# A change to a kernel

A Trainium2 kernel in raw Bass. Each change is traced through the code before it is run; then its result is given, and at the end why.

## The inputs

The reference program's inputs, by name, type and shape:

~~~text
x: float32 [4096, 512]
adj: float32 [4096, 4096]
L0_gnn_Wq: float32 [512, 512]
L0_gnn_bq: float32 [512]
L0_gnn_Wk: float32 [512, 512]
L0_gnn_bk: float32 [512]
L0_gnn_Wv: float32 [512, 512]
L0_gnn_bv: float32 [512]
L1_gnn_W1: float32 [512, 128]
L1_gnn_b1: float32 [128]
L1_gnn_W2: float32 [128, 512]
L1_gnn_b2: float32 [512]
~~~

## The kernel

This version passes the check below. Parts that the changes do not touch are left out, as marked.

~~~python
import math
from contextlib import ExitStack
import concourse.bass as bass
from concourse import mybir
F32 = mybir.dt.float32
F16 = mybir.dt.float16
BF16 = mybir.dt.bfloat16
U32 = mybir.dt.uint32
ALU = mybir.AluOpType
ACT = mybir.ActivationFunctionType
AX = mybir.AxisListType.X
ALL_MAX = bass.bass_isa.ReduceOp.max
P = 128
N, D, F = 4096, 512, 128
KD = D // P
NT = N // P
BANK = 512
XG = 4
IW = 256
IT = IW // P
NI = N // IW
NB = N // IW
NS = NI * NB
RING = 20
LAG = NB + 2
EXP_LAG = LAG - 1
STAGE = 3
ADJ_RING = 2
U_BANKS = 2 * IT
EPS = 1e-5
TOP = 2.0 ** 13
TINY = 2.0 ** -40
EXP_BITS = 0x7F800000
LOGIT = 0.5 / math.sqrt(D)
P_UP = 2.0 ** 12
X1_UP = 2.0 ** 10
Y_DOWN = 2.0 ** -18
X1_RING = 8
Y_FIRST = NS + 1
CW = 2 * IW
NC = N // CW
UNITS = NC * NB
UNIT = 2 * IT * IW
RAW_RING = 6
SLOTS = 33
Z_RING = 2
O_RING = 4
TW = CW // P
ORDER = [list(range(NC)), list(range(NC))[::-1]]
EARLY = 14
Y_LAST = (5, 9)
OUT_AT = 1
O_AT = (3, 6, 9, 12)
def unit_plan():
    units, loads, slot_of = [], [], {}
    free = [(0, slot) for slot in range(SLOTS)]
    for conv in range(2):
        for k, ic in enumerate(ORDER[conv]):
            for b in range(NB):
                n = len(units)
                load = None
                if conv == 0 or (ic, b) not in slot_of:
                    after, slot_of[ic, b] = free.pop(0)
                    load = len(loads)
                    loads.append((ic, b, slot_of[ic, b], after))
                units.append((conv, k, ic, b, load))
                if conv or n < UNITS - SLOTS:
                    free.append((n + 1, slot_of.pop((ic, b))))
    split_at = [[] for _ in units]
    for conv, first, end, start in ((0, EARLY, UNITS, 0), (1, UNITS, len(loads), 2)):
        for load in range(first, end):
            split_at[UNITS * conv + start + (load - first) * (UNITS - 1 - start) // (end - first)].append(load)
    own = {u[4]: n for n, u in enumerate(units)}
    for n, ls in enumerate(split_at):
        assert all(loads[l][3] <= n and own[l] >= n for l in ls)
    return units, loads, split_at
def gnn_program(nc, x, adj, wq, bq, wk, bk, wv, bv, w1, b1, w2, b2, out, x1_dram, g_dram, at_dram):
    with ExitStack() as ctx:
        def sb(name, shape, dt):
            return ctx.enter_context(nc.sbuf_tensor(name, shape, dt))
        def sem(name):
            return ctx.enter_context(nc.semaphore(name))
# ... lines 83 to 91 left out
        den = sb("den", [P, BANK], F32)
# ... lines 93 to 102 left out
        b1_c = sb("b1_c", [P, 1], F32)
# ... lines 104 to 106 left out
        mv = sb("mv", [P, IT, 2], F32)
        veps = sb("veps", [P, IT], F32)
        rstd = sb("rstd", [P, IT], F32)
        h_max = sb("h_max", [P, NC], F32)
        names = ["m0", "m1", "m2", "m3", "st_m", "st_wv", "st_w1", "st_gb", "mx_m", "mx_wv", "mx_w1", "mx_gb",
                 "e_m", "e_wv", "e_w1", "s_m", "s_wv", "s_w1", "mx_bv", "st_x", "mx_x", "e_x", "s_x", "k_g", "k_v",
                 "bound", "e_v", "s_v", "e_g", "s_g", "k_gs", "k_u", "k_l", "c0", "t0", "t1", "st_a", "mx_a",
                 "e_a", "s_a", "inv_h", "e_h", "s_h", "inv_z", "minus_half"]
        sc = sb("sc", [P, len(names)], F32)
        col = {name: sc[:, i:i + 1] for i, name in enumerate(names)}
        def cols(first, last):
            return sc[:, names.index(first):names.index(last) + 1]
        def flat(ap):
            return ap.rearrange("p a b -> p (a b)")
        def xt_block(part, k, tile, width=P):
            return xT[:, part, k * N + tile * P:k * N + tile * P + width]
        xt_tiles = [xT[:, part, :].rearrange("p (k n) -> p k n", k=KD) for part in range(2)]
# ... lines 124 to 137 left out
        hT = xt_f32[:, 0:N]
# ... lines 139 to 145 left out
        split = [flat(gT[:, :, :])[:, 2 * UNIT * i:2 * UNIT * (i + 1)] for i in range(2)]
# ... lines 147 to 151 left out
        split = [a.rearrange("p (two n) -> p two n", two=2) for a in split]
        assert len(split) == SLOTS
        h_hl = y_hl
        ht_place = [hT[:, D * i:D * (i + 1)] for i in range(8)]
        z_f, o_row, w2_s, b2_row = ht_place[0:2], ht_place[2:6], ht_place[6], ht_place[7]
        x1_res = [rest[:, D * i:D * (i + 1)] for i in range(O_RING)]
        bank = [ctx.enter_context(nc.psum_tensor(f"bank{i}", [P, BANK], F32)) for i in range(8)]
# ... lines 159 to 162 left out
        acc_bank = bank[4:6]
        ht_bank = bank[0:3]
        o_bank = [bank[6], bank[7], bank[3]]
        d_small, d_wq, d_wk, d_wv, d_w1, d_late, d_x1 = (
            sem(s) for s in ("d_small", "d_wq", "d_wk", "d_wv", "d_w1", "d_late", "d_x1"))
# ... lines 168 to 175 left out
        d_res = [sem(f"d_res{i}") for i in range(O_RING)]
        d_out = [sem(f"d_out{i}") for i in range(O_RING)]
        p_pre, p_xt, p_v, p_g, p_at, p_qk, p_mt, p_mr, p_pv, p_den, p_x1t, p_y, p_unit, p_ht, p_o = (
            sem("p_" + s) for s in "pre xt v g at qk mt mr pv den x1t y unit ht o".split())
        a_pre, a_xt, a_v, a_gf, a_g, a_at, a_exp, a_p, a_mr, a_w1, a_x1t, a_y, a_unit, a_h, a_ht, a_z = (
            sem("a_" + s) for s in "pre xt v gf g at exp p mr w1 x1t y unit h ht z".split())
        v_st, v_sc, v_sx, v_pre, v_xt, v_c, v_vf, v_v, v_g, v_add, v_run, v_fold, v_diag, v_sub, v_p, v_abs = (
            sem("v_" + s) for s in "st sc sx pre xt c vf v g add run fold diag sub p abs".split())
        v_r, v_var, v_x1, v_w1, v_x1t, v_y, v_sa, v_scales, v_unit, v_h, v_ht, v_or, v_ovar, v_o, v_chain = (
            sem("v_" + s) for s in "r var x1 w1 x1t y sa scales unit h ht or ovar o chain".split())
        g_id, g_ar, g_den, g_rstd, g_res, g_orstd = (sem("g_" + s) for s in "id ar den rstd res orstd".split())
        units, loads, split_at = unit_plan()
        block = ctx.enter_context(nc.Block())
        @block.sync
        def _(sp):
            sp.dma_start(bq_c[:, :], bq.rearrange("(p k) -> p k", k=KD)).then_inc(d_small, 16)
            sp.dma_start(bk_c[:, :], bk.rearrange("(p k) -> p k", k=KD)).then_inc(d_small, 16)
            sp.dma_start(b1_c[:, :], b1.rearrange("(p o) -> p o", o=1)).then_inc(d_small, 16)
            sp.dma_start(wq_raw, wq.rearrange("(p k) d -> p k d", k=KD)).then_inc(d_wq, 16)
            sp.dma_start(wk_raw, wk.rearrange("(p k) d -> p k d", k=KD)).then_inc(d_wk, 16)
            sp.dma_start(bv_row, bv.rearrange("(o d) -> o d", o=1).broadcast_to([P, D])).then_inc(d_small, 16)
            sp.dma_start(w1_stat, w1.rearrange("(p k) f -> p (k f)", k=KD)).then_inc(d_small, 16)
            sp.dma_start(wv_raw, wv.rearrange("(k p) d -> p k d", p=P)).then_inc(d_wv, 16)
# ... lines 199 to 201 left out
            def load_adj(q):
                i, b = divmod(2 * q, NB)
                sp.dma_start(adj_in[:, q % ADJ_RING, :, :],
                             adj[IW * i:IW * (i + 1), IW * b:IW * (b + 2)].rearrange("(t p) c -> p t c", p=P)
                             ).then_inc(d_adj[q % ADJ_RING], 16)
            def load_gt(i):
                sp.dma_start(gT[:, i % 2, :], g_dram[i]).then_inc(d_gt[i % 2], 16)
# ... lines 209 to 230 left out
            def load_raw(l):
                ic, b = loads[l][:2]
                if l >= RAW_RING:
                    sp.wait_ge(a_unit, l - RAW_RING + 1)
                    sp.wait_ge(v_unit, l - RAW_RING + 1)
                sp.dma_start(raw[l % RAW_RING].rearrange("p (i c) -> p i c", i=2),
                             at_dram.rearrange("(c i b) p n -> c b p i n", i=2, b=NB)[ic, b]
                             ).then_inc(d_raw[l % RAW_RING], 16)
            def load_x1(t):
                if t >= X1_RING:
                    sp.wait_ge(p_x1t, t - X1_RING + 1)
                sp.dma_start(x1_in[t % X1_RING], x1_dram[P * t:P * (t + 1), :]).then_inc(d_x1in[t % X1_RING], 16)
            x1_loads = 0
            for s in range(NS + LAG + 4):
# ... lines 245 to 273 left out
                if s > Y_FIRST:
                    for _ in range(2):
                        if x1_loads < NT - 2 and (x1_loads < NT - 4 or s >= NS + 7):
                            load_x1(x1_loads)
                            x1_loads += 1
            sp.wait_ge(v_x1, NI)
            sp.dma_start(x1_chunks[NI - 1], xr[:, :, :]).then_inc(d_x1, 16)
            for l in range(RAW_RING + EARLY, len(loads)):
                if l == UNITS + RAW_RING + NC:
                    sp.wait_ge(p_ht, NC)
                    sp.dma_start(w2_s, w2[:, :]).then_inc(d_late, 16)
                    sp.dma_start(b2_row, b2.rearrange("(o d) -> o d", o=1).broadcast_to([P, D])).then_inc(d_late, 16)
                load_raw(l)
        @block.tensor
        def _(pe):
            def product(dst, pairs):
                for i, (ah, al, bh, bl) in enumerate(pairs):
                    pe.matmul(dst, ah, bh, start=(i == 0), stop=False)
                    pe.matmul(dst, ah, bl, start=False, stop=False)
                    last = pe.matmul(dst, al, bh, start=False, stop=(i == len(pairs) - 1))
                return last
            def accumulate(dst, pairs):
                for i, (a, b) in enumerate(pairs):
                    last = pe.matmul(dst, a, b, start=(i == 0), stop=(i == len(pairs) - 1))
                return last
# ... lines 299 to 322 left out
            def x_transpose(t):
                pe.wait_ge(d_x[t // XG], 16)
                if t >= 2:
                    pe.wait_ge(a_xt, t - 1)
                    pe.wait_ge(v_xt, t - 1)
                for k in range(KD):
                    last = pe.transpose(xt_bank[t % 2][:, P * k:P * (k + 1)], xv[:, t, P * k:P * (k + 1)], ident[:, :])
                last.then_inc(p_xt, 1)
# ... lines 331 to 353 left out
            def adj_transpose(s):
                q = s // 2
                pe.wait_ge(d_adj[q % ADJ_RING], 16 * (q // ADJ_RING + 1))
                if s >= 1:
                    pe.wait_ge(a_at, s)
                for jj in range(IT):
                    for t in range(IT):
                        c = IW * (s % 2) + P * jj
                        last = pe.transpose(a_bank[:, IW * jj + P * t:IW * jj + P * (t + 1)],
                                            adj_in[:, q % ADJ_RING, t, c:c + P], ident[:, :])
                last.then_inc(p_at, 1)
            def logits(s):
                i, b = divmod(s, NB)
                if b == 0:
                    pe.wait_ge(d_gt[i % 2], 16 * (i // 2 + 1))
                if s >= 2:
                    pe.wait_ge(v_add, s - 1)
                g = gT[:, i % 2, :].rearrange("p (two k n) -> p two k n", two=2, k=KD)
                for jj in range(IT):
                    last = product(s_bank[s % 2][:, IW * jj:IW * (jj + 1)],
                                   [(xt_block(0, k, IT * b + jj), xt_block(1, k, IT * b + jj), g[:, 0, k, :], g[:, 1, k, :])
                                    for k in range(KD)])
                last.then_inc(p_qk, 1)
            def max_transpose(i):
                pe.wait_ge(v_fold, i + 1)
                if i >= 2:
                    pe.wait_ge(v_r, IT * (i - 1))
                for t in range(IT):
                    last = pe.transpose(misc[:, P * t:P * (t + 1)], fold[:, P * t:P * (t + 1)], ident[:, :])
                last.then_inc(p_mt, 1)
            def max_to_row(i):
                pe.wait_ge(v_diag, i + 1)
                pe.matmul(misc[:, 0:IW], ones[:, :], fold[:, :], start=True, stop=True).then_inc(p_mr, 1)
# ... lines 387 to 406 left out
            def denominators(i):
                pe.wait_ge(g_den, NB * (i + 1))
                pe.wait_ge(a_mr, min(i + 2, NI))
                for t in range(IT):
                    last = accumulate(misc[:, t:t + 1], [(den[:, IW * jj + P * t:IW * jj + P * (t + 1)], ones[:, 0:1])
                                                         for jj in range(IT)])
                last.then_inc(p_den, 1)
# ... lines 414 to 460 left out
                    denominators(j - 2)
            def h_transpose(g):
                pe.wait_ge(v_h, g + 1)
                if g >= 3:
                    pe.wait_ge(a_ht, g - 2)
                    pe.wait_ge(v_ht, g - 2)
                for i in range(TW):
                    last = pe.transpose(ht_bank[g % 3][:, P * i:P * (i + 1)],
                                        hT[:, CW * g + P * i:CW * g + P * (i + 1)], ident[:, :])
                last.then_inc(p_ht, 1)
            def o_rows(n):
                k, i = divmod(n, TW)
                if i == 0:
                    pe.wait_ge(a_z, k + 1)
                if n >= 3:
                    pe.wait_ge(v_or, n - 2)
                pe.matmul(o_bank[n % 3][:, :], z_f[k % Z_RING][:, P * i:P * (i + 1)], w2_s, start=True, stop=True).then_inc(p_o, 1)
            pe.wait_ge(a_y, NT // 2 - 1)
            pe.wait_ge(v_y, NT // 2 - 1)
            pe.wait_ge(v_r, NT - IT)
            unit_split = {(ic, b): split[slot] for ic, b, slot, _ in loads[:UNITS]}
            for conv, k, ic, b, load in units:
# ... lines 483 to 487 left out
                if n == 0:
# ... lines 489 to 493 left out
                    if b == NB - 1:
                        pe.wait_ge(a_y, NT // 2)
                        pe.wait_ge(v_y, NT // 2)
                if b == 0 and 2 <= n <= NC + 1:
                    pe.wait_ge(a_h, n - 1)
                if b == 0 and n > NC + 1:
                    pe.wait_ge(a_z, n - NC - 1)
                if conv == 1 and k == 0 and b == 0:
                    for g in range(3):
                        h_transpose(g)
                if conv == 1 and k == 0 and b % 2 == 0:
                    if b // 2 + 3 < NC:
                        h_transpose(b // 2 + 3)
                    pe.wait_ge(a_ht, b // 2 + 1)
                    pe.wait_ge(v_ht, b // 2 + 1)
                dst = acc_bank[n % 2][:, :].rearrange("p (i c) -> p i c", i=2)
                rhs = [unit_split[ic, b][:, part, :].rearrange("p (i j c) -> p i j c", i=2, j=IT) for part in range(2)]
                lhs = (y_hl, h_hl)[conv]
                for jj in range(IT):
# ... lines 513 to 515 left out
                    pe.matmul(dst, wh, rl, start=False, stop=False)
                    last = pe.matmul(dst, wl, rh, start=False, stop=(b == NB - 1 and jj == IT - 1))
                last.then_inc(p_unit, 1)
                if conv == 1 and k >= 1 and b in O_AT:
                    if k == 1 and b == O_AT[0]:
                        pe.wait_ge(d_late, 32)
                        pe.wait_ge(v_r, NT)
                    o_rows(TW * (k - 1) + O_AT.index(b))
            for n in range(NT - TW, NT):
                o_rows(n)
        @block.scalar
        def _(act):
# ... lines 528 to 534 left out
            def xt_hi(t):
                act.wait_ge(p_xt, t + 1)
                act.activation(xt_tiles[0][:, :, P * t:P * (t + 1)], xt_bank[t % 2][:, :].rearrange("p (k n) -> p k n", k=KD),
                               ACT.Identity, scale=col["s_x"]).then_inc(a_xt, 1)
# ... lines 539 to 566 left out
            def x1_hi(t):
                act.wait_ge(p_x1t, t + 1)
                if t >= 2:
                    act.wait_ge(p_y, t // 2)
                act.activation(x1T[t % 2][:, 0, :], bank[t % 2][:, :], ACT.Copy, scale=X1_UP).then_inc(a_x1t, 1)
            def y_hi(n):
                act.wait_ge(p_y, n + 1)
                act.activation(y_hl[:, 0, 2 * n:2 * n + 2, :], a_bank[:, 0:2 * F].rearrange("p (t f) -> p t f", f=F),
                               ACT.Copy, scale=Y_DOWN).then_inc(a_y, 1)
            def h_out(n):
                act.wait_ge(p_unit, NB * (n + 1))
                act.activation(hT[:, CW * n:CW * (n + 1)], acc_bank[n % 2][:, :], ACT.Relu, bias=b1_c[:, :],
                               scale=col["inv_h"]).then_inc(a_h, 1)
            def z_out(n):
                act.wait_ge(p_unit, NB * (NC + n + 1))
                if n >= Z_RING:
                    act.wait_ge(p_o, TW * (n - Z_RING + 1))
                act.activation(z_f[n % Z_RING], acc_bank[n % 2][:, :], ACT.Copy, scale=col["inv_z"]).then_inc(a_z, 1)
            def unit_hi(load):
                _, _, slot, after = loads[load]
                if load == 0:
                    act.wait_ge(v_sa, 1)
                act.wait_ge(d_raw[load % RAW_RING], 16 * (load // RAW_RING + 1))
                if 4 <= load < 4 + RING // 2:
                    last = NS - RING + 2 * (load - 4) + 2
# ... lines 592 to 601 left out
            for s in range(NS + LAG):
                if s < NS:
# ... lines 604 to 607 left out
                    elif s == 0:
                        act.wait_ge(v_g, NT // XG * KD)
                        act.wait_ge(v_c, NT)
                    act.activation(stage[:, s % STAGE, :], a_bank[:, :], ACT.Copy).then_inc(a_at, 1)
                e = s - EXP_LAG
                if 0 <= e < NS:
                    act.wait_ge(v_sub, e + 1)
                    p = ring[:, e % RING, :]
                    act.activation(p, p, ACT.Exp, scale=2.0).then_inc(a_exp, 1)
                    if e >= 2:
                        act.wait_ge(p_pv, e - 1)
                    act.wait_ge(a_exp, e + 1)
                    act.activation(pT[:, e % 2, 0, :], p, ACT.Copy, scale=P_UP).then_inc(a_p, 1)
                j, b = divmod(s, NB)
                if b == 0 and 1 <= j <= NI:
                    act.wait_ge(p_mr, j)
                    if j >= 2:
                        act.wait_ge(v_sub, NB * (j - 1))
                    act.activation(max_row[:, :], misc[:, 0:IW], ACT.Copy).then_inc(a_mr, 1)
                if s == NS:
                    act.wait_ge(d_w1, 16)
                    act.activation(w1_hl[:, 0, :, :].rearrange("p k f -> p (k f)"), w1_raw, ACT.Identity,
                                   scale=col["s_w1"]).then_inc(a_w1, 1)
                y = s - Y_FIRST
                if 0 < y < NT // 2:
                    y_hi(y - 1)
                if 0 <= y < NT // 2 - 1:
                    x1_hi(2 * y)
                    x1_hi(2 * y + 1)
                if s >= NS + LAG - EARLY:
                    unit_hi(s - (NS + LAG - EARLY))
            for n, (conv, k, ic, b, _) in enumerate(units):
# ... lines 640 to 645 left out
                    y_hi(NT // 2 - 1)
                if conv == 1 and k == 0 and b == 0:
                    h_out(NC - 1)
                    for g in range(NC):
                        act.wait_ge(p_ht, g + 1)
                        act.activation(h_hl[:, 0, TW * g:TW * (g + 1), :], ht_bank[g % 3][:, :].rearrange("p (t f) -> p t f", f=F),
                                       ACT.Copy).then_inc(a_ht, 1)
                elif b == OUT_AT and k >= 1:
                    (h_out, z_out)[conv](k - 1)
            z_out(NC - 1)
        @block.vector
        def _(dve):
            chained = [0]
            def link(ins):
                chained[0] += 1
                ins.then_inc(v_chain, 1)
                dve.wait_ge(v_chain, chained[0])
            def abs_max(dst, src):
                return dve.tensor_reduce(dst, src, AX, ALU.max, apply_absolute_value=True)
            def power(dst, src):
                link(dve.tensor_scalar(dst, src, TINY, None, ALU.max))
                link(dve.tensor_scalar(dst.bitcast(U32), dst.bitcast(U32), EXP_BITS, None, ALU.bitwise_and))
            def scale_of(dst, power_of):
                link(dve.reciprocal(dst, power_of))
                link(dve.tensor_scalar(dst, dst, TOP, None, ALU.mult))
            def minus_hi(dst, src, scale, hi):
                return dve.scalar_tensor_tensor(dst, src, scale, hi, ALU.mult, ALU.subtract)
            def group_max(i):
                dve.wait_ge(d_x[i], 16)
                link(abs_max(x_max[:, i:i + 1], flat(xv[:, XG * i:XG * (i + 1), :])))
# ... lines 676 to 726 left out
            def xt_lo(t):
                dve.wait_ge(a_xt, t + 1)
                minus_hi(xt_tiles[1][:, :, P * t:P * (t + 1)], xt_bank[t % 2][:, :].rearrange("p (k n) -> p k n", k=KD),
                         col["s_x"], xt_tiles[0][:, :, P * t:P * (t + 1)]).then_inc(v_xt, 1)
            def g_lo(n):
                dve.wait_ge(a_g, n + 1)
                hi, lo = (g_out[n // KD % 2][:, part, n % KD, :] for part in range(2))
                dve.tensor_tensor(lo, g_row[n % 2], hi, ALU.subtract).then_inc(v_g, 1)
# ... lines 735 to 740 left out
                dve.tensor_tensor_reduce(unused, xv[:, t, :], c_row, 1.0, 0.0, ALU.mult, ALU.add, col["t0"]).then_inc(v_c, 1)
                dve.wait_ge(v_c, t + 1)
                link(dve.tensor_scalar(c_all[:, t:t + 1], col["t0"], col["c0"], LOGIT, ALU.add, ALU.mult))
# ... lines 744 to 755 left out
            def halves(ap):
                return ap.rearrange("p (j i) -> p j i", j=IT)
            def subtract_max(e):
                if e % NB == 0:
                    dve.wait_ge(a_mr, e // NB + 1)
                    dve.wait_ge(v_run, e + NB)
                p = ring[:, e % RING, :]
                dve.tensor_tensor(halves(p), halves(p), max_row[:, :].unsqueeze(1).broadcast_to([P, IT, IW]),
                                  ALU.subtract).then_inc(v_sub, 1)
            def add_adj(s):
                dve.wait_ge(p_qk, s + 1)
                dve.wait_ge(a_at, s + 1)
                if s >= RING:
                    dve.wait_ge(a_p, s - RING + 1)
                    dve.wait_ge(v_p, s - RING + 1)
                    dve.wait_ge(g_den, s - RING + 1)
                elif s == 0:
                    for i in range(2):
                        dve.wait_ge(d_gout[i], 32 * (NT // XG // 2))
                dve.scalar_tensor_tensor(ring[:, s % RING, :], s_bank[s % 2][:, :], col["k_l"], stage[:, s % STAGE, :],
                                         ALU.mult, ALU.add).then_inc(v_add, 1)
            def running_max(s):
                dve.wait_ge(v_add, s + 1)
                b = s % NB
                if b >= 2:
                    dve.wait_ge(v_run, s)
                if b == 0:
                    return
                before = ring[:, (s - 1) % RING, :] if b == 1 else run_max[:, :]
                dve.tensor_tensor(run_max[:, :], before, ring[:, s % RING, :], ALU.max).then_inc(v_run, 1 + (b == 1))
            def fold_max(i):
                dve.wait_ge(v_run, NB * (i + 1))
                if i >= 1:
                    dve.wait_ge(p_mr, i)
                dve.tensor_tensor(fold[:, :], run_max[:, 0:IW], run_max[:, IW:2 * IW], ALU.max).then_inc(v_fold, 1)
            def max_diagonals(i):
                dve.wait_ge(p_mt, i + 1)
                link(dve.tensor_reduce(q_max[:, :], misc[:, 0:IW].rearrange("p (t n) -> p t n", t=IT), AX, ALU.max))
                c = c_all[:, IT * i:IT * (i + 1)]
                link(dve.tensor_tensor(q_max[:, :], q_max[:, :], c, ALU.add))
                link(dve.tensor_tensor(q_max[:, :], q_max[:, :], c, ALU.subtract))
                for t in range(IT):
                    last = dve.tensor_scalar(fold[:, P * t:P * (t + 1)], ident[:, :], q_max[:, t:t + 1], None, ALU.mult)
                    if t < IT - 1:
                        link(last)
                last.then_inc(v_diag, 1)
            def p_lo(e):
                dve.wait_ge(a_p, e + 1)
                minus_hi(pT[:, e % 2, 1, :], ring[:, e % RING, :], P_UP, pT[:, e % 2, 0, :]).then_inc(v_p, 1)
            def adj_maximum(s):
                i, b = divmod(s, NB)
                abs_max(adj_max[:, b:b + 1], stage[:, s % STAGE, :]).then_inc(v_abs, 1)
                if b == NB - 1:
                    dve.wait_ge(v_abs, s + 1)
                    link(dve.tensor_reduce(adj_all[:, i:i + 1], adj_max[:, :], AX, ALU.max))
# ... lines 811 to 825 left out
            def normalise(i):
                dve.wait_ge(g_rstd, i + 1)
                for t in range(IT):
                    ins = dve.tensor_scalar(xr[:, t, :], xr[:, t, :], mv[:, t, 0:1], rstd[:, t:t + 1], ALU.subtract, ALU.mult)
                ins.then_inc(v_x1, 1)
            def x1_lo(t):
                dve.wait_ge(a_x1t, t + 1)
                minus_hi(x1T[t % 2][:, 1, :], bank[t % 2][:, :], X1_UP, x1T[t % 2][:, 0, :]).then_inc(v_x1t, 1)
            def y_lo(n):
                dve.wait_ge(a_y, n + 1)
                minus_hi(y_hl[:, 1, 2 * n:2 * n + 2, :].rearrange("p t f -> p (t f)"), a_bank[:, 0:2 * F], Y_DOWN,
                         y_hl[:, 0, 2 * n:2 * n + 2, :].rearrange("p t f -> p (t f)")).then_inc(v_y, 1)
            def unit_lo(load):
                slot = loads[load][2]
                dve.wait_ge(a_unit, load + 1)
                minus_hi(split[slot][:, 1, :], raw[load % RAW_RING], col["s_a"], split[slot][:, 0, :]).then_inc(v_unit, 1)
            for s in range(NS + LAG + 4):
# ... lines 843 to 852 left out
                        fold_max(j)
                elif s == NS:
                    max_diagonals(j - 1)
                if 0 <= e < NS:
                    p_lo(e)
                if s < NS:
                    adj_maximum(s)
# ... lines 860 to 863 left out
                if s == NS:
                    dve.tensor_reduce(col["st_a"], adj_all[:, :], AX, ALU.max).then_inc(v_st, 1)
                    dve.wait_ge(a_w1, 1)
                    minus_hi(w1_hl[:, 1, :, :].rearrange("p k f -> p (k f)"), w1_raw, col["s_w1"],
                             w1_hl[:, 0, :, :].rearrange("p k f -> p (k f)")).then_inc(v_w1, 1)
                if s == NS + 4:
                    dve.wait_ge(g_ar, 3)
                    power(col["e_a"], col["mx_a"])
                    scale_of(col["s_a"], col["e_a"])
                    dve.tensor_scalar(col["inv_h"], col["e_a"], col["e_w1"], 1 / (TOP * TOP * X1_UP * Y_DOWN),
                                      ALU.mult, ALU.mult).then_inc(v_sa, 1)
                y = s - Y_FIRST
                if 0 < y < NT // 2:
                    y_lo(y - 1)
                if 0 <= y < NT // 2 - 1:
                    x1_lo(2 * y)
                    x1_lo(2 * y + 1)
                if NS + LAG - EARLY <= s < NS + LAG:
                    unit_lo(s - (NS + LAG - EARLY))
            def o_stats(n):
                o = o_row[n % O_RING]
                dve.wait_ge(p_o, n + 1)
                dve.wait_ge(g_res, n + 1)
                if n >= O_RING:
                    dve.wait_ge(d_out[n % O_RING], 16 * (n // O_RING))
                dve.tensor_tensor(o, o_bank[n % 3][:, :], x1_res[n % O_RING], ALU.add).then_inc(v_or, 1)
                dve.wait_ge(v_or, n + 1)
                link(dve.bn_stats(bn[:, :], o))
                link(dve.bn_aggr(mv[:, n % 2, :], bn[:, :]))
                dve.tensor_scalar(veps[:, n % 2:n % 2 + 1], mv[:, n % 2, 1:2], EPS, None, ALU.add).then_inc(v_ovar, 1)
            def o_normalise(n):
                dve.wait_ge(g_orstd, n + 1)
                o = o_row[n % O_RING]
                dve.tensor_scalar(o, o, mv[:, n % 2, 0:1], rstd[:, n % 2:n % 2 + 1], ALU.subtract, ALU.mult).then_inc(v_o, 1)
            def h_maximum(n):
                dve.wait_ge(a_h, n + 1)
                link(abs_max(h_max[:, n:n + 1], hT[:, CW * n:CW * (n + 1)]))
            for n, (conv, k, ic, b, _) in enumerate(units):
                for load in split_at[n]:
                    unit_lo(load)
# ... lines 904 to 909 left out
                    h_maximum(k - 1)
                if conv == 1 and k == 0 and b == 0:
                    h_maximum(NC - 1)
                    link(dve.tensor_reduce(col["t0"], h_max[:, :], AX, ALU.max))
                    power(col["e_h"], col["t0"])
                    scale_of(col["s_h"], col["e_h"])
                    link(dve.tensor_scalar(col["inv_z"], col["e_h"], col["e_a"], 1 / TOP ** 2, ALU.mult, ALU.mult))
                    for g in range(NC):
                        dve.tensor_scalar(hT[:, CW * g:CW * (g + 1)], hT[:, CW * g:CW * (g + 1)], col["s_h"], None,
                                          ALU.mult).then_inc(v_h, 1)
                    for g in range(NC):
                        dve.wait_ge(a_ht, g + 1)
                        minus_hi(h_hl[:, 1, TW * g:TW * (g + 1), :].rearrange("p t f -> p (t f)"), ht_bank[g % 3][:, :], 1.0,
                                 h_hl[:, 0, TW * g:TW * (g + 1), :].rearrange("p t f -> p (t f)")).then_inc(v_ht, 1)
                if conv == 1 and k >= 1:
                    if b - 1 in O_AT:
                        o_stats(TW * (k - 1) + O_AT.index(b - 1))
                    if b - 2 in O_AT:
                        o_normalise(TW * (k - 1) + O_AT.index(b - 2))
            for n in range(NT - TW, NT):
                o_stats(n)
                o_normalise(n)
        @block.gpsimd
        def _(pool):
            pool.memset(ident[:, :], 0.0).then_inc(g_id, 1)
            pool.memset(ones[:, :], 1.0)
            pool.memset(col["minus_half"], -0.5)
            pool.wait_ge(g_id, 1)
            pool.affine_select(out=ident[:, :], in_=ident[:, :], compare_op=ALU.not_equal, fill=1.0, base=0,
                               pattern=[[-1, P]], channel_multiplier=1).then_inc(g_id, 1)
            pool.wait_ge(v_st, 5)
            pool.partition_all_reduce(cols("mx_m", "mx_gb"), cols("st_m", "st_gb"), P, ALL_MAX).then_inc(g_ar, 1)
            pool.wait_ge(v_st, 6)
            pool.partition_all_reduce(col["mx_x"], col["st_x"], P, ALL_MAX).then_inc(g_ar, 1)
            for s in range(NS + LAG + 4):
                e = s - EXP_LAG
                if 0 <= e < NS:
                    i, b = divmod(e, NB)
                    pool.wait_ge(a_exp, e + 1)
                    if b == 0 and i >= 1:
                        pool.wait_ge(p_den, i)
                    if b == 0:
                        pool.tensor_copy(den[:, :], ring[:, e % RING, :]).then_inc(g_den, 1)
                    else:
                        pool.wait_ge(g_den, e)
                        pool.tensor_tensor(den[:, :], den[:, :], ring[:, e % RING, :], ALU.add).then_inc(g_den, 1)
                if s % NB == 1 + IT and s // NB >= 2:
                    i = s // NB - 2
                    pool.wait_ge(v_var, i + 1)
                    for t in range(IT):
                        last = pool.tensor_tensor(rstd[:, t:t + 1], veps[:, t:t + 1], col["minus_half"], ALU.pow)
                    last.then_inc(g_rstd, 1)
                if s == NS + 1:
                    pool.wait_ge(v_st, 7)
                    pool.partition_all_reduce(col["mx_a"], col["st_a"], P, ALL_MAX).then_inc(g_ar, 1)
            def tile_of(n):
                return TW * ORDER[1][n // TW] + n % TW
            def load_residual(n):
                t = tile_of(n)
                pool.dma_start(x1_res[n % O_RING], x1_dram[P * t:P * (t + 1), :]).then_inc(d_res[n % O_RING], 16)
            pool.wait_ge(d_x1, 16 * NI)
            pool.wait_ge(p_y, NT // 2)
            for n in range(O_RING):
                load_residual(n)
            pool.wait_ge(d_late, 32)
            for n in range(NT + 1):
                if n < NT:
                    pool.wait_ge(d_res[n % O_RING], 16 * (n // O_RING + 1))
                    pool.tensor_tensor(x1_res[n % O_RING], x1_res[n % O_RING], b2_row, ALU.add).then_inc(g_res, 1)
                    pool.wait_ge(v_ovar, n + 1)
                    pool.tensor_tensor(rstd[:, n % 2:n % 2 + 1], veps[:, n % 2:n % 2 + 1], col["minus_half"],
                                       ALU.pow).then_inc(g_orstd, 1)
                if n >= 1:
                    t = tile_of(n - 1)
                    pool.wait_ge(v_o, n)
                    pool.dma_start(out[P * t:P * (t + 1), :], o_row[(n - 1) % O_RING]).then_inc(d_out[(n - 1) % O_RING], 16)
                    if n - 1 + O_RING < NT:
                        load_residual(n - 1 + O_RING)
            for i in range(O_RING):
                pool.wait_ge(d_out[i], 16 * (NT // O_RING))
_INPUTS = ["x", "adj", "L0_gnn_Wq", "L0_gnn_bq", "L0_gnn_Wk", "L0_gnn_bk", "L0_gnn_Wv", "L0_gnn_bv",
           "L1_gnn_W1", "L1_gnn_b1", "L1_gnn_W2", "L1_gnn_b2"]
def kernel(**inputs):
    import numpy as np
    import concourse.bacc as bacc
    from concourse.bass_utils import run_bass_kernel_spmd
    nc = bacc.Bacc("TRN2", target_bir_lowering=False, num_devices=1)
    arrays = {f"in_{name}": np.ascontiguousarray(inputs[name]) for name in _INPUTS}
    args = [nc.dram_tensor(name, a.shape, mybir.dt.from_np(a.dtype), kind="ExternalInput").ap() for name, a in arrays.items()]
    out = nc.dram_tensor("out", (N, D), F32, kind="ExternalOutput").ap()
    x1_dram = nc.dram_tensor("x1_dram", (N, D), F32, kind="Internal").ap()
    g_dram = nc.dram_tensor("g_dram", (NI, P, 2 * KD * IW), F16, kind="Internal").ap()
    at_dram = nc.dram_tensor("at_dram", (NS, P, BANK), F32, kind="Internal").ap()
    gnn_program(nc, *args, out, x1_dram, g_dram, at_dram)
    return run_bass_kernel_spmd(nc, [arrays], core_ids=[0]).results[0]["out"]
~~~

## The check

Each version is built for the chip and then run in the instruction-level simulator with its race detector on. The run must end, and the outputs must be finite and agree with the reference within bounds. A version can fail by a data race, a semaphore race, a deadlock, NaN or inf, wrong values, a read of memory that it has not written, or a refusal by the build. The simulator fills memory that was never written with NaN and refuses most reads of bytes that still belong to an earlier tile.

## Change 1, to the kernel above

~~~diff
--- before.py
+++ after.py
@@ -44,6 +44,7 @@
 RAW_RING = 6
 SLOTS = 33
 Z_RING = 2
+H_BANKS = 3
 O_RING = 4
 TW = CW // P
 ORDER = [list(range(NC)), list(range(NC))[::-1]]
@@ -108,10 +109,12 @@
         veps = sb("veps", [P, IT], F32)
         rstd = sb("rstd", [P, IT], F32)
         h_max = sb("h_max", [P, NC], F32)
+        shift = sb("shift", [P, 2], F32)
+        minus_mean = sb("minus_mean", [P, 2], F32)
         names = ["m0", "m1", "m2", "m3", "st_m", "st_wv", "st_w1", "st_gb", "mx_m", "mx_wv", "mx_w1", "mx_gb",
                  "e_m", "e_wv", "e_w1", "s_m", "s_wv", "s_w1", "mx_bv", "st_x", "mx_x", "e_x", "s_x", "k_g", "k_v",
                  "bound", "e_v", "s_v", "e_g", "s_g", "k_gs", "k_u", "k_l", "c0", "t0", "t1", "st_a", "mx_a",
-                 "e_a", "s_a", "inv_h", "e_h", "s_h", "inv_z", "minus_half"]
+                 "e_a", "s_a", "inv_h", "e_h", "s_h", "inv_z", "minus_half", "minus_one"]
         sc = sb("sc", [P, len(names)], F32)
         col = {name: sc[:, i:i + 1] for i, name in enumerate(names)}
         def cols(first, last):
@@ -177,13 +180,13 @@
         d_out = [sem(f"d_out{i}") for i in range(O_RING)]
         p_pre, p_xt, p_v, p_g, p_at, p_qk, p_mt, p_mr, p_pv, p_den, p_x1t, p_y, p_unit, p_ht, p_o = (
             sem("p_" + s) for s in "pre xt v g at qk mt mr pv den x1t y unit ht o".split())
-        a_pre, a_xt, a_v, a_gf, a_g, a_at, a_exp, a_p, a_mr, a_w1, a_x1t, a_y, a_unit, a_h, a_ht, a_z = (
-            sem("a_" + s) for s in "pre xt v gf g at exp p mr w1 x1t y unit h ht z".split())
+        a_pre, a_xt, a_v, a_gf, a_g, a_at, a_exp, a_p, a_mr, a_w1, a_x1t, a_y, a_unit, a_h, a_ht, a_z, a_o = (
+            sem("a_" + s) for s in "pre xt v gf g at exp p mr w1 x1t y unit h ht z o".split())
         v_st, v_sc, v_sx, v_pre, v_xt, v_c, v_vf, v_v, v_g, v_add, v_run, v_fold, v_diag, v_sub, v_p, v_abs = (
             sem("v_" + s) for s in "st sc sx pre xt c vf v g add run fold diag sub p abs".split())
-        v_r, v_var, v_x1, v_w1, v_x1t, v_y, v_sa, v_scales, v_unit, v_h, v_ht, v_or, v_ovar, v_o, v_chain = (
-            sem("v_" + s) for s in "r var x1 w1 x1t y sa scales unit h ht or ovar o chain".split())
-        g_id, g_ar, g_den, g_rstd, g_res, g_orstd = (sem("g_" + s) for s in "id ar den rstd res orstd".split())
+        v_r, v_var, v_x1, v_w1, v_x1t, v_y, v_sa, v_scales, v_unit, v_hmax, v_h, v_ht, v_or, v_ovar, v_chain = (
+            sem("v_" + s) for s in "r var x1 w1 x1t y sa scales unit hmax h ht or ovar chain".split())
+        g_id, g_ar, g_den, g_rstd, g_res, g_norm, g_orstd = (sem("g_" + s) for s in "id ar den rstd res norm orstd".split())
         units, loads, split_at = unit_plan()
         block = ctx.enter_context(nc.Block())
         @block.sync
@@ -278,12 +281,35 @@
                             x1_loads += 1
             sp.wait_ge(v_x1, NI)
             sp.dma_start(x1_chunks[NI - 1], xr[:, :, :]).then_inc(d_x1, 16)
-            for l in range(RAW_RING + EARLY, len(loads)):
-                if l == UNITS + RAW_RING + NC:
-                    sp.wait_ge(p_ht, NC)
-                    sp.dma_start(w2_s, w2[:, :]).then_inc(d_late, 16)
-                    sp.dma_start(b2_row, b2.rearrange("(o d) -> o d", o=1).broadcast_to([P, D])).then_inc(d_late, 16)
-                load_raw(l)
+            def rows_of(n):
+                t = TW * ORDER[1][n // TW] + n % TW
+                return slice(P * t, P * (t + 1))
+            def load_residual(n):
+                sp.dma_start(x1_res[n % O_RING], x1_dram[rows_of(n), :]).then_inc(d_res[n % O_RING], 16)
+            def store_output(n):
+                sp.wait_ge(a_o, n + 1)
+                sp.dma_start(out[rows_of(n), :], o_row[n % O_RING]).then_inc(d_out[n % O_RING], 16)
+                if n + O_RING < NT:
+                    load_residual(n + O_RING)
+            for n, (conv, k, ic, b, _) in enumerate(units):
+                for load in split_at[n]:
+                    if load == UNITS + NC:
+                        sp.wait_ge(p_ht, NC)
+                        sp.dma_start(w2_s, w2[:, :]).then_inc(d_late, 16)
+                        sp.dma_start(b2_row, b2.rearrange("(o d) -> o d", o=1).broadcast_to([P, D])).then_inc(d_late, 16)
+                    if load + RAW_RING < len(loads):
+                        load_raw(load + RAW_RING)
+                if n == UNITS:
+                    sp.wait_ge(d_x1, 16 * NI)
+                    sp.wait_ge(p_y, NT // 2)
+                    for tile in range(O_RING):
+                        load_residual(tile)
+                if conv == 1 and k >= 1 and b - 3 in O_AT:
+                    store_output(TW * (k - 1) + O_AT.index(b - 3))
+            for n in range(NT - TW, NT):
+                store_output(n)
+            for i in range(O_RING):
+                sp.wait_ge(d_out[i], 16 * (NT // O_RING))
         @block.tensor
         def _(pe):
             def product(dst, pairs):
@@ -461,11 +487,11 @@
                     denominators(j - 2)
             def h_transpose(g):
                 pe.wait_ge(v_h, g + 1)
-                if g >= 3:
-                    pe.wait_ge(a_ht, g - 2)
-                    pe.wait_ge(v_ht, g - 2)
+                if g >= H_BANKS:
+                    pe.wait_ge(a_ht, g - H_BANKS + 1)
+                    pe.wait_ge(v_ht, g - H_BANKS + 1)
                 for i in range(TW):
-                    last = pe.transpose(ht_bank[g % 3][:, P * i:P * (i + 1)],
+                    last = pe.transpose(ht_bank[g % H_BANKS][:, P * i:P * (i + 1)],
                                         hT[:, CW * g + P * i:CW * g + P * (i + 1)], ident[:, :])
                 last.then_inc(p_ht, 1)
             def o_rows(n):
@@ -499,11 +525,9 @@
                 if b == 0 and n > NC + 1:
                     pe.wait_ge(a_z, n - NC - 1)
                 if conv == 1 and k == 0 and b == 0:
-                    for g in range(3):
+                    for g in range(H_BANKS):
                         h_transpose(g)
                 if conv == 1 and k == 0 and b % 2 == 0:
-                    if b // 2 + 3 < NC:
-                        h_transpose(b // 2 + 3)
                     pe.wait_ge(a_ht, b // 2 + 1)
                     pe.wait_ge(v_ht, b // 2 + 1)
                 dst = acc_bank[n % 2][:, :].rearrange("p (i c) -> p i c", i=2)
@@ -516,6 +540,8 @@
                     pe.matmul(dst, wh, rl, start=False, stop=False)
                     last = pe.matmul(dst, wl, rh, start=False, stop=(b == NB - 1 and jj == IT - 1))
                 last.then_inc(p_unit, 1)
+                if conv == 1 and k == 0 and b % 2 == 0 and b // 2 + H_BANKS < NC:
+                    h_transpose(b // 2 + H_BANKS)
                 if conv == 1 and k >= 1 and b in O_AT:
                     if k == 1 and b == O_AT[0]:
                         pe.wait_ge(d_late, 32)
@@ -574,9 +600,17 @@
                 act.activation(y_hl[:, 0, 2 * n:2 * n + 2, :], a_bank[:, 0:2 * F].rearrange("p (t f) -> p t f", f=F),
                                ACT.Copy, scale=Y_DOWN).then_inc(a_y, 1)
             def h_out(n):
-                act.wait_ge(p_unit, NB * (n + 1))
+                act.wait_ge(v_hmax, n + 1)
                 act.activation(hT[:, CW * n:CW * (n + 1)], acc_bank[n % 2][:, :], ACT.Relu, bias=b1_c[:, :],
                                scale=col["inv_h"]).then_inc(a_h, 1)
+            def h_hi(g):
+                act.wait_ge(p_ht, g + 1)
+                act.activation(h_hl[:, 0, TW * g:TW * (g + 1), :], ht_bank[g % H_BANKS][:, :].rearrange("p (t f) -> p t f", f=F),
+                               ACT.Copy).then_inc(a_ht, 1)
+            def o_normalise(n):
+                act.wait_ge(g_orstd, n + 1)
+                o, i = o_row[n % O_RING], n % 2
+                act.activation(o, o, ACT.Identity, bias=shift[:, i:i + 1], scale=rstd[:, i:i + 1]).then_inc(a_o, 1)
             def z_out(n):
                 act.wait_ge(p_unit, NB * (NC + n + 1))
                 if n >= Z_RING:
@@ -609,6 +643,9 @@
                         act.wait_ge(v_g, NT // XG * KD)
                         act.wait_ge(v_c, NT)
                     act.activation(stage[:, s % STAGE, :], a_bank[:, :], ACT.Copy).then_inc(a_at, 1)
+                y = s - Y_FIRST
+                if 0 < y < NT // 2:
+                    y_hi(y - 1)
                 e = s - EXP_LAG
                 if 0 <= e < NS:
                     act.wait_ge(v_sub, e + 1)
@@ -628,9 +665,6 @@
                     act.wait_ge(d_w1, 16)
                     act.activation(w1_hl[:, 0, :, :].rearrange("p k f -> p (k f)"), w1_raw, ACT.Identity,
                                    scale=col["s_w1"]).then_inc(a_w1, 1)
-                y = s - Y_FIRST
-                if 0 < y < NT // 2:
-                    y_hi(y - 1)
                 if 0 <= y < NT // 2 - 1:
                     x1_hi(2 * y)
                     x1_hi(2 * y + 1)
@@ -646,13 +680,17 @@
                     y_hi(NT // 2 - 1)
                 if conv == 1 and k == 0 and b == 0:
                     h_out(NC - 1)
-                    for g in range(NC):
-                        act.wait_ge(p_ht, g + 1)
-                        act.activation(h_hl[:, 0, TW * g:TW * (g + 1), :], ht_bank[g % 3][:, :].rearrange("p (t f) -> p t f", f=F),
-                                       ACT.Copy).then_inc(a_ht, 1)
-                elif b == OUT_AT and k >= 1:
+                    for g in range(H_BANKS - 1):
+                        h_hi(g)
+                if conv == 1 and k == 0 and b % 2 == 0 and b // 2 + H_BANKS - 1 < NC:
+                    h_hi(b // 2 + H_BANKS - 1)
+                if b == OUT_AT and k >= 1:
                     (h_out, z_out)[conv](k - 1)
+                if conv == 1 and k >= 1 and b - 2 in O_AT:
+                    o_normalise(TW * (k - 1) + O_AT.index(b - 2))
             z_out(NC - 1)
+            for n in range(NT - TW, NT):
+                o_normalise(n)
         @block.vector
         def _(dve):
             chained = [0]
@@ -853,6 +891,14 @@
                         fold_max(j)
                 elif s == NS:
                     max_diagonals(j - 1)
+                y = s - Y_FIRST
+                if 0 < y < NT // 2:
+                    y_lo(y - 1)
+                if NS + LAG - EARLY < s <= NS + LAG:
+                    unit_lo(s - 1 - (NS + LAG - EARLY))
+                if 0 <= y < NT // 2 - 1:
+                    x1_lo(2 * y)
+                    x1_lo(2 * y + 1)
                 if 0 <= e < NS:
                     p_lo(e)
                 if s < NS:
@@ -872,14 +918,6 @@
                     scale_of(col["s_a"], col["e_a"])
                     dve.tensor_scalar(col["inv_h"], col["e_a"], col["e_w1"], 1 / (TOP * TOP * X1_UP * Y_DOWN),
                                       ALU.mult, ALU.mult).then_inc(v_sa, 1)
-                y = s - Y_FIRST
-                if 0 < y < NT // 2:
-                    y_lo(y - 1)
-                if 0 <= y < NT // 2 - 1:
-                    x1_lo(2 * y)
-                    x1_lo(2 * y + 1)
-                if NS + LAG - EARLY <= s < NS + LAG:
-                    unit_lo(s - (NS + LAG - EARLY))
             def o_stats(n):
                 o = o_row[n % O_RING]
                 dve.wait_ge(p_o, n + 1)
@@ -889,15 +927,21 @@
                 dve.tensor_tensor(o, o_bank[n % 3][:, :], x1_res[n % O_RING], ALU.add).then_inc(v_or, 1)
                 dve.wait_ge(v_or, n + 1)
                 link(dve.bn_stats(bn[:, :], o))
+                if n >= 2:
+                    dve.wait_ge(g_orstd, n - 1)
                 link(dve.bn_aggr(mv[:, n % 2, :], bn[:, :]))
                 dve.tensor_scalar(veps[:, n % 2:n % 2 + 1], mv[:, n % 2, 1:2], EPS, None, ALU.add).then_inc(v_ovar, 1)
-            def o_normalise(n):
-                dve.wait_ge(g_orstd, n + 1)
-                o = o_row[n % O_RING]
-                dve.tensor_scalar(o, o, mv[:, n % 2, 0:1], rstd[:, n % 2:n % 2 + 1], ALU.subtract, ALU.mult).then_inc(v_o, 1)
             def h_maximum(n):
-                dve.wait_ge(a_h, n + 1)
-                link(abs_max(h_max[:, n:n + 1], hT[:, CW * n:CW * (n + 1)]))
+                dve.wait_ge(p_unit, NB * (n + 1))
+                dve.tensor_reduce(h_max[:, n:n + 1], acc_bank[n % 2][:, :], AX, ALU.max).then_inc(v_hmax, 1)
+            def h_scaled(g):
+                dve.wait_ge(a_h, g + 1)
+                h = hT[:, CW * g:CW * (g + 1)]
+                dve.tensor_scalar(h, h, col["s_h"], None, ALU.mult).then_inc(v_h, 1)
+            def h_lo(g):
+                dve.wait_ge(a_ht, g + 1)
+                minus_hi(h_hl[:, 1, TW * g:TW * (g + 1), :].rearrange("p t f -> p (t f)"), ht_bank[g % H_BANKS][:, :], 1.0,
+                         h_hl[:, 0, TW * g:TW * (g + 1), :].rearrange("p t f -> p (t f)")).then_inc(v_ht, 1)
             for n, (conv, k, ic, b, _) in enumerate(units):
                 for load in split_at[n]:
                     unit_lo(load)
@@ -910,30 +954,31 @@
                     h_maximum(k - 1)
                 if conv == 1 and k == 0 and b == 0:
                     h_maximum(NC - 1)
+                    dve.wait_ge(v_hmax, NC)
                     link(dve.tensor_reduce(col["t0"], h_max[:, :], AX, ALU.max))
+                    link(dve.tensor_scalar(col["t0"], col["t0"], col["inv_h"], b1_c[:, :], ALU.mult, ALU.add))
                     power(col["e_h"], col["t0"])
                     scale_of(col["s_h"], col["e_h"])
+                    for g in range(H_BANKS):
+                        h_scaled(g)
+                    for g in range(H_BANKS - 1):
+                        h_lo(g)
                     link(dve.tensor_scalar(col["inv_z"], col["e_h"], col["e_a"], 1 / TOP ** 2, ALU.mult, ALU.mult))
-                    for g in range(NC):
-                        dve.tensor_scalar(hT[:, CW * g:CW * (g + 1)], hT[:, CW * g:CW * (g + 1)], col["s_h"], None,
-                                          ALU.mult).then_inc(v_h, 1)
-                    for g in range(NC):
-                        dve.wait_ge(a_ht, g + 1)
-                        minus_hi(h_hl[:, 1, TW * g:TW * (g + 1), :].rearrange("p t f -> p (t f)"), ht_bank[g % 3][:, :], 1.0,
-                                 h_hl[:, 0, TW * g:TW * (g + 1), :].rearrange("p t f -> p (t f)")).then_inc(v_ht, 1)
-                if conv == 1 and k >= 1:
-                    if b - 1 in O_AT:
-                        o_stats(TW * (k - 1) + O_AT.index(b - 1))
-                    if b - 2 in O_AT:
-                        o_normalise(TW * (k - 1) + O_AT.index(b - 2))
+                if conv == 1 and k == 0 and b % 2 == 0:
+                    if b // 2 + H_BANKS < NC:
+                        h_scaled(b // 2 + H_BANKS)
+                    if b // 2 + H_BANKS - 1 < NC:
+                        h_lo(b // 2 + H_BANKS - 1)
+                if conv == 1 and k >= 1 and b - 1 in O_AT:
+                    o_stats(TW * (k - 1) + O_AT.index(b - 1))
             for n in range(NT - TW, NT):
                 o_stats(n)
-                o_normalise(n)
         @block.gpsimd
         def _(pool):
             pool.memset(ident[:, :], 0.0).then_inc(g_id, 1)
             pool.memset(ones[:, :], 1.0)
             pool.memset(col["minus_half"], -0.5)
+            pool.memset(col["minus_one"], -1.0)
             pool.wait_ge(g_id, 1)
             pool.affine_select(out=ident[:, :], in_=ident[:, :], compare_op=ALU.not_equal, fill=1.0, base=0,
                                pattern=[[-1, P]], channel_multiplier=1).then_inc(g_id, 1)
@@ -962,31 +1007,23 @@
                 if s == NS + 1:
                     pool.wait_ge(v_st, 7)
                     pool.partition_all_reduce(col["mx_a"], col["st_a"], P, ALL_MAX).then_inc(g_ar, 1)
-            def tile_of(n):
-                return TW * ORDER[1][n // TW] + n % TW
-            def load_residual(n):
-                t = tile_of(n)
-                pool.dma_start(x1_res[n % O_RING], x1_dram[P * t:P * (t + 1), :]).then_inc(d_res[n % O_RING], 16)
-            pool.wait_ge(d_x1, 16 * NI)
-            pool.wait_ge(p_y, NT // 2)
-            for n in range(O_RING):
-                load_residual(n)
+            def residual(n):
+                pool.wait_ge(d_res[n % O_RING], 16 * (n // O_RING + 1))
+                pool.tensor_tensor(x1_res[n % O_RING], x1_res[n % O_RING], b2_row, ALU.add).then_inc(g_res, 1)
             pool.wait_ge(d_late, 32)
-            for n in range(NT + 1):
-                if n < NT:
-                    pool.wait_ge(d_res[n % O_RING], 16 * (n // O_RING + 1))
-                    pool.tensor_tensor(x1_res[n % O_RING], x1_res[n % O_RING], b2_row, ALU.add).then_inc(g_res, 1)
-                    pool.wait_ge(v_ovar, n + 1)
-                    pool.tensor_tensor(rstd[:, n % 2:n % 2 + 1], veps[:, n % 2:n % 2 + 1], col["minus_half"],
-                                       ALU.pow).then_inc(g_orstd, 1)
-                if n >= 1:
-                    t = tile_of(n - 1)
-                    pool.wait_ge(v_o, n)
-                    pool.dma_start(out[P * t:P * (t + 1), :], o_row[(n - 1) % O_RING]).then_inc(d_out[(n - 1) % O_RING], 16)
-                    if n - 1 + O_RING < NT:
-                        load_residual(n - 1 + O_RING)
-            for i in range(O_RING):
-                pool.wait_ge(d_out[i], 16 * (NT // O_RING))
+            for n in range(2):
+                residual(n)
+            for n in range(NT):
+                if n + 2 < NT:
+                    residual(n + 2)
+                i = n % 2
+                pool.wait_ge(v_ovar, n + 1)
+                if n >= 2:
+                    pool.wait_ge(a_o, n - 1)
+                pool.tensor_tensor(minus_mean[:, i:i + 1], mv[:, i, 0:1], col["minus_one"], ALU.mult).then_inc(g_norm, 1)
+                pool.tensor_tensor(rstd[:, i:i + 1], veps[:, i:i + 1], col["minus_half"], ALU.pow).then_inc(g_norm, 1)
+                pool.wait_ge(g_norm, 2 * (n + 1))
+                pool.tensor_tensor(shift[:, i:i + 1], minus_mean[:, i:i + 1], rstd[:, i:i + 1], ALU.mult).then_inc(g_orstd, 1)
 _INPUTS = ["x", "adj", "L0_gnn_Wq", "L0_gnn_bq", "L0_gnn_Wk", "L0_gnn_bk", "L0_gnn_Wv", "L0_gnn_bv",
            "L1_gnn_W1", "L1_gnn_b1", "L1_gnn_W2", "L1_gnn_b2"]
 def kernel(**inputs):
~~~

### Trace

1. The diff, in order.
- Constants and SBUF: `H_BANKS = 3`, `shift`, `minus_mean` [P,2], column `minus_one`.
- Semaphores: `a_o`, `v_hmax`, `g_norm` in, `v_o` out.
- SP: raw loads follow `split_at`, and SP now issues residual loads and output stores.
- PE: `h_transpose` beyond the first three follows a unit's matmuls.
- ACT: `h_out` waits `v_hmax`; `h_hi` is spread over b; `o_normalise` arrives; `y_hi` moves before the exp.
- DVE: `y_lo`, `unit_lo`, `x1_lo` move before `p_lo`, with `unit_lo` one step later; `h_maximum` reads PSUM; `h_scaled` and `h_lo` are spread.
- Pool: DMAs go; `minus_mean`, `rstd`, `shift` are computed.

2. Space and counts. SBUF grows by 8+8+4 bytes per partition, small. Two semaphores are added net, to roughly a hundred. `minus_one` is last in `names`, so the `cols(...)` ranges are unchanged. It is written by Pool's `memset` beside `minus_half` before the incrementing `affine_select`. Its reader is Pool, behind its wait for `v_ovar`, which follows PE's wait for `g_id` 2.

3. Raw loads. Formerly l ran from 20. Now load 14 gives 20, and the last is 222 (128 + 95 loads). The w2 trigger is load 136, hence l=142, which equals the old `UNITS + RAW_RING + NC`. Load 136 sits at n=130+8*125//95=140, b=12 of k=0. `p_ht` 8 comes after PE's b=8 unit, which depends on nothing SP holds back. `load_raw(load+6)` waits `a_unit`, `v_unit` of load+1, the conversion scheduled at the same n, so SP stays six loads ahead.

4. Maximum of h. `h_maximum(n)` waits `p_unit` NB*(n+1), reads `acc_bank[n % 2]`, increments `v_hmax`; `h_out(n)` waits `v_hmax` n+1. So DVE and ACT do not meet in a bank. PE reuses the bank after `a_h`, which follows the DVE read. Does dropping abs break values? h is relu(acc*inv_h+b1) with positive `inv_h`, so max(acc)*inv_h+b1 is its maximum when positive; otherwise h is zero and `power` clamps at TINY. Scale and `inv_z` stay per partition. DVE's new read of `inv_h` was written before `v_sa`; ACT's `unit_hi(0)` waits for it and DVE waits `a_unit`, so it is ordered. `wait_ge(v_hmax, NC)` covers the eight columns.

5. Is `b1_c` landed for DVE? It shares `d_small` with `w1_stat` and the biases, whose statistics DVE forms before `v_st` 5. The wait itself is in omitted lines, but a wait for any of those transfers needs the full count to be meaningful.

6. Could ACT's wait on `v_hmax` close a cycle? ACT reaches `h_out(k-1)` at b=1. The b of DVE's `h_maximum(k-1)` lies in omitted lines; if it were later than 1, `unit_lo` there would need an ACT `unit_hi` behind the wait. The constant `OUT_AT` suggests b=1, where `unit_hi` of that n precedes. This stays a residual risk. At conv 1 b=0 both sides are printed: DVE needs only `p_unit` 128, then ACT's `h_out(7)` runs.

7. Spread transposes. At b=0 DVE scales 0,1,2, does lo 0,1, writes `inv_z`, scales 3, then lo 2. ACT does hi 0,1, then 2. PE transposes 0,1,2, runs the unit, then transposes 3 with `v_h` 4, `a_ht` 1, `v_ht` 1. At b=2: DVE scale 4, lo 3, needing PE's transpose 3 behind unit b=0. At b=8 scale 7, lo 6; at b=10 hi 7, lo 7. PE at b=14 waits `a_ht` 8, already reached. Bank g%3 is rewritten only after both readers of g-3. DVE's `unit_lo(128)` at n=130 (b=2) may need slot release at p_unit 129, meaning unit b=0 done; that needs only lo 0. Load 130 at n=132 needs p_unit 131, unit b=2, which needs `v_ht` 2, done. No cycle.

8. Is moved `inv_z` ordered before `z_out(0)`? It is linked before `h_scaled(3)`; PE's transpose 3 waits `v_h` 4; `p_unit` 144 follows. Ordered. `z_f` overlays hT columns 0 to 1023, and all eight transposes precede that count as well; MATMULs complete in order by the Trainium skill's TensorE page.

9. Moves in the main loop. `unit_lo` runs s=261..274, loads 0..13, within 278; `v_sa` is made at s=260, before. Could `x1_lo` before `p_lo` deadlock? At s, ACT's `x1_hi` follows exp e=s-17 and its `p_pv` e-1 wait, attend(e-2), which needs `p_lo` of step s-2. `LAG` = `EXP_LAG`+1 implies PE's attend at s takes e=s-18, whose `p_lo` ran at s-1. PE's ordering is partly omitted, but these constants leave a step of room. ACT's `y_hi` before exp needs `p_y` y, from x1 halves made at s-1. `unit_hi(13)` at s=273 has `last`=256, matching `p_lo(255)` at s=272.

10. Output normalisation. For n≥2, `bn_aggr` waits `g_orstd` n-1, so Pool finished reading mv and veps of n-2. Pool waits `a_o` n-1 before rewriting `rstd` and `shift` of n-2. `g_norm` 2(n+1) orders both factors before `shift`. ACT waits `g_orstd` n+1, which follows `v_ovar` and hence the linked `bn_stats` reading o. The value o*rstd - mean*rstd is the same function. ACTIVATE takes [128,1] bias and scale, and Pool touches SBUF only.

11. Store cycle. PE rows at b=3, DVE b=4, ACT b=5, SP b=6. SP blocks at b=6 having loaded six ahead, so ACT can reach b=5. Pool loop 2 does `residual(4)`, needing `store_output(0)` and `a_o` 1, already due. `o_stats(4)` needs `d_out[0]` 16, from k=1 b=6; n=7 needs store 3, k=1 b=15, earlier than k=2 b=13. Tail: store 27 at k=7 b=15, then 28..31; each `d_out` ends at 128. `x1_res` reload follows `a_o`, which implies `v_or` and `g_res`. Each d_res slot has one load in flight.

12. First residual loads. SP keeps both old waits, `d_x1` 256 and `p_y` 16. Pool's earlier den work is covered because PE's `denominators` waited `g_den` before the last of those y rows.

13. Weighing. No printed line gives a fault. The riskiest new access is DVE's read of `acc_bank` beside ACT's, closed by `act.wait_ge(v_hmax, n + 1)`. What remains is the hidden b of `h_maximum`, and PE's partly omitted order in the loop; either would give a deadlock. The forecast is a pass.

Verdict before the run: it passes the check (chance of passing: 80 in 100).

### Result

The version passed the check.

## Why change 1 passed

A near version failed with a data race:

~~~text
PsumBankConflict: PSUM bank conflict (core 0): Activation READ(bank4) and the earlier DVE READ(bank4) both use PSUM bank 4, partitions 0-31, and nothing orders them: the earlier instruction is DVE instruction #1964 and engine Activation is only synchronized with DVE instructions through #1957.
Prior Instruction I-25837 : DVE TensorReduce wait:S[p_unit]>=16 out=[dt.float32@h_max_set:[[8, 128], [1, 1]]] in=[dt.float32@bank4_set:[[512, 128], [1, 512]]] op=AluOpType.max axis=AxisListType.X  update:S[v_hmax]++1
[cut]
~~~

From that version to this one:

~~~diff
--- before.py
+++ after.py
@@ -523,5 +523,4 @@
                 if b == 0 and 2 <= n <= NC + 1:
                     pe.wait_ge(a_h, n - 1)
-                    pe.wait_ge(v_hmax, n - 1)
                 if b == 0 and n > NC + 1:
                     pe.wait_ge(a_z, n - NC - 1)
@@ -602,5 +601,5 @@
                                ACT.Copy, scale=Y_DOWN).then_inc(a_y, 1)
             def h_out(n):
-                act.wait_ge(p_unit, NB * (n + 1))
+                act.wait_ge(v_hmax, n + 1)
                 act.activation(hT[:, CW * n:CW * (n + 1)], acc_bank[n % 2][:, :], ACT.Relu, bias=b1_c[:, :],
                                scale=col["inv_h"]).then_inc(a_h, 1)
~~~

The change makes DVE's `h_maximum` read `acc_bank[n % 2]` straight from PSUM, and ACT's `h_out` reads the same bank. If both waited only for `p_unit`, both could start when the unit sum finishes. Here DVE waits `p_unit` at `NB * (n + 1)`, reduces and raises `v_hmax`, and `act.wait_ge(v_hmax, n + 1)` holds ACT until that reduction is complete. That wait also implies that the matmuls are done.

The near version had `act.wait_ge(p_unit, NB * (n + 1))` in `h_out`. Its message shows the DVE TensorReduce waiting for `p_unit` >= 16 and reading bank 4 into `h_max`, which is `h_maximum(0)`. The unordered Activation read of bank 4 is most likely `h_out(0)`. The rule is in the message and in the Trainium skill's PSUM page: two engines may not access one bank and quadrant at once, two reads included.

The near version also made PE wait for `v_hmax`. That guarded reuse of the bank by matmuls but did not order ACT against DVE. PE can drop the wait, since `a_h` now implies `v_hmax`. In the kernel before the change DVE read `hT` after `a_h`, so it did not touch the bank here.

The trace in hindsight. The forecast was right. Step 4 decided it: `h_out(n)` waits for `v_hmax`, so "DVE and ACT do not meet in a bank", and step 13 named the same line. The counts hold on recounting: 223 loads, load 136 at n=140, `p_unit` 144 for `z_out(0)`, `unit_lo` at s=261 to 274, and store 27 at k=7, b=15. Steps 5, 6, 9 and 12 rest partly on left-out lines: the `d_small` wait, the b of `h_maximum`, the order of attend and the y rows. The pass settles the deadlock doubts of steps 6 and 9 for the simulator. A chip run is not run.

To carry over. When a reduction is moved from an SBUF copy to the PSUM bank that another engine also reads, check that one reader waits for the other's completion: a shared wait on the matmul semaphore, or a wait on PE alone, does not order the two reads.
